# A change to a kernel

A Trainium2 kernel in Tile for eight cores. Each change is traced through the code before it is run; then its result is given, and at the end why.

## The inputs

From the reference program:

~~~python
kernel_name = 'mk_conv_attn_hybrid_d2_conv_nchw128_f0d9c6'
~~~

The reference program's inputs, by name, type and shape, before any split over the cores:

~~~text
x: bfloat16 [4, 128, 64, 64]
L0_conv_Wq: bfloat16 [64, 128]
L0_conv_sq: bfloat16 [64]
L0_conv_bq: bfloat16 [64]
L0_conv_Wk: bfloat16 [64, 128]
L0_conv_sk: bfloat16 [64]
L0_conv_bk: bfloat16 [64]
L0_conv_Wvg: bfloat16 [256, 128]
L0_conv_svg: bfloat16 [256]
L0_conv_bvg: bfloat16 [256]
L0_conv_Wp: bfloat16 [128, 128]
L0_conv_sp: bfloat16 [128]
L0_conv_bp: bfloat16 [128]
L1_attn_W: bfloat16 [128, 128]
L1_attn_b: bfloat16 [128]
L1_ffn_W: bfloat16 [128, 128]
L1_ffn_V: bfloat16 [128, 128]
L1_ffn_gamma: bfloat16 [128]
L1_ffn_beta: bfloat16 [128]
~~~

## The kernel

This version passes the check below. Parts that the changes do not touch are left out, as marked.

~~~python
import contextlib
import ml_dtypes
import numpy as np
import concourse.bass as bass
import concourse.tile as tile
from concourse import mybir
from concourse.libnrt import (
    PhysicalAddress,
    get_dma_mask_from_physical,
    logical_to_physical_core_id,
)
F32 = mybir.dt.float32
BF = mybir.dt.bfloat16
AF = mybir.ActivationFunctionType
ALU = mybir.AluOpType
GROUPS = [list(range(8))]
P = 128
NARMS = 512
SHIFT_B = 64.0
WARM = 6
LCH = 4
SUM_LO = 1e-30
SUM_HI = 1e30
VV_MAX = 1.25
def input_shard_spec():
    return {}
def _target(arm, rank, limit=16):
    lg = arm.logical - arm.logical % 8 + rank
    phys = logical_to_physical_core_id(lg, arm.node_id_4, trn_type="TRN2")
    mask = get_dma_mask_from_physical(arm.pa.phys, phys)
    engines = [e for e in range(16) if mask >> e & 1][:limit]
    assert len(engines) == limit
    pa = PhysicalAddress.from_phys(phys, node_id=arm.node_id_4)
    return pa.pnc, pa.rid, sum(1 << e for e in engines)
def fallback(tc, x, out, *, wqT, wkT, wvgT, wpT, w1, w2, vT, rowt, qk4, ones_bf, mhalf, consts, ident_bf, identg, gam, bet):
    nc = tc.nc
    v, a, pe, gp = nc.vector, nc.scalar, nc.tensor, nc.gpsimd
    X = mybir.AxisListType.X
    ident = consts[:, 0:128]
    with contextlib.ExitStack() as st:
# ... lines 41 to 44 left out
        t2T = big.tile([P, 4, 4096], F32, name="f_t2T")
        x2T = big.tile([P, 4, 4096], BF, name="f_x2T")
        bst = big.tile([P, 128, 6], F32, name="f_bst")
        w2T = big.tile([P, P], BF, name="f_w2T")
        def psum(dt=F32):
            return pss.tile([P, 512 if dt == F32 else 1024], dt, name="fs", tag="fs")
        def rsqrt(dst, var, eps):
            v.tensor_scalar(out=dst, in0=var, scalar1=eps, scalar2=None, op0=ALU.add)
            gp.tensor_tensor(out=dst, in0=dst, in1=mhalf[:, 0:1], op=ALU.pow)
        def layer_norm(src, dst):
            s6 = wk_.tile([P, 6], F32, name="fs6")
            mv = wk_.tile([P, 2], F32, name="fmv")
            rs = wk_.tile([P, 1], F32, name="frs")
            v.bn_stats(out=s6[:], in_=src)
            v.bn_aggr(out=mv[:], in_=s6[:])
            rsqrt(rs[:], mv[:, 1:2], 1e-5)
            v.tensor_scalar(out=dst, in0=src, scalar1=mv[:, 0:1], scalar2=rs[:], op0=ALU.subtract, op1=ALU.mult)
        def transposed(src, dst):
            t = psum(BF)
            pe.transpose(out=t[:, 0:128], in_=src, identity=ident_bf[:])
            v.tensor_copy(out=dst, in_=t[:, 0:128])
        def attend(q, keys, vals):
            m8 = wk_.tile([P, 8], F32, name="fm8")
            for c in range(8):
                s = psum()
                pe.matmul(s[:], lhsT=q, rhs=keys[:, c * 512 : (c + 1) * 512], start=True, stop=True)
                v.tensor_reduce(out=m8[:, c : c + 1], in_=s[:], axis=X, op=ALU.max)
            nm = wk_.tile([P, 1], F32, name="fnm")
            v.tensor_reduce(out=nm[:], in_=m8[:], axis=X, op=ALU.max)
            v.tensor_scalar(out=nm[:], in0=nm[:], scalar1=-1.0, scalar2=None, op0=ALU.mult)
            o = pso.tile([P, 512], F32, name="fo", tag="fo")
            for c in range(8):
                s = psum()
                pe.matmul(s[:], lhsT=q, rhs=keys[:, c * 512 : (c + 1) * 512], start=True, stop=True)
                p = wk_.tile([P, 512], BF, name="fp")
# ... lines 80 to 83 left out
                pT = wk_.tile([P, 512], BF, name="fpT")
                v.tensor_copy(out=pT[:], in_=t[:, 0:512])
                for k in range(4):
                    pe.matmul(
                        o[:, 0:129], lhsT=pT[:, k * 128 : (k + 1) * 128], rhs=vals[:, c * 4 + k, 0:129],
                        start=(c == 0 and k == 0), stop=(c == 7 and k == 3),
                    )
            oc = wk_.tile([P, 129], F32, name="foc")
            v.tensor_copy(out=oc[:], in_=o[:, 0:129])
            r = wk_.tile([P, 1], F32, name="fr")
# ... lines 94 to 96 left out
        with tc.sbuf_pool(name="fbat", bufs=1) as bat:
            xk = bat.tile([P, 4096], BF, name="f_x")
            xn = bat.tile([P, 4096], BF, name="f_xn")
            q2T = xn
            qf = bat.tile([P, 4096], BF, name="f_q")
            kf = bat.tile([P, 4096], BF, name="f_k")
            va = bat.tile([P, 32, 132], BF, name="f_v")
            ga = bat.tile([P, 32, P], BF, name="f_g")
            t1 = bat.tile([P, 32, P], F32, name="f_t1")
            xl = bat.tile([P, 32, 132], BF, name="f_xl")
            gst = bat.tile([P, 8, 6], F32, name="f_gst")
            gm = bat.tile([P, 8], F32, name="f_gm")
            v.memset(va[:], 1.0)
            v.memset(xl[:], 1.0)
            with tc.For_i(0, 4, 1) as b:
# ... lines 112 to 133 left out
                for t in range(32):
# ... lines 135 to 138 left out
                    tmp = wk_.tile([P, P], BF, name="ftmp")
                    a.activation(tmp[:], s[:, 128:256], AF.Tanh, scale=0.5)
                    v.tensor_scalar(out=ga[:, t, :], in0=tmp[:], scalar1=0.25, scalar2=0.25, op0=ALU.mult, op1=ALU.add)
                with tc.For_i(0, 32, 1) as qt:
                    oc, r = attend(qf[0:64, bass.ds(qt * 128, 128)], kf[0:64, :], va)
                    tm = wk_.tile([P, P], BF, name="ftm")
                    v.tensor_scalar(out=tm[:], in0=oc[:, 0:128], scalar1=r[:, 0:1], scalar2=1.0, op0=ALU.mult, op1=ALU.add)
                    v.tensor_tensor(out=tm[:], in0=tm[:], in1=ga[:, bass.ds(qt, 1), :].rearrange("p t c -> p (t c)"), op=ALU.mult)
                    gT = wk_.tile([P, P], BF, name="fgT")
# ... lines 148 to 152 left out
                    tt = wk_.tile([P, P], F32, name="ftt")
                    v.tensor_copy(out=tt[:], in_=y[:, 0:128])
                    v.tensor_copy(out=t1[:, bass.ds(qt, 1), :].rearrange("p t c -> p (t c)"), in_=tt[:])
                    xx = wk_.tile([P, P], BF, name="fxx")
                    layer_norm(tt[:], xx[:])
                    v.tensor_copy(out=xl[:, bass.ds(qt, 1), 0:128].rearrange("p t c -> p (t c)"), in_=xx[:])
                    xT = wk_.tile([P, P], BF, name="fxT")
# ... lines 160 to 163 left out
                with tc.For_i(0, 32, 1) as qt:
                    oc, r = attend(q2T[:, bass.ds(qt * 128, 128)], q2T, xl)
                    t2 = wk_.tile([P, P], F32, name="ft2")
                    v.scalar_tensor_tensor(
                        out=t2[:], in0=oc[:, 0:128], scalar=r[:, 0:1],
                        in1=t1[:, bass.ds(qt, 1), :].rearrange("p t c -> p (t c)"), op0=ALU.mult, op1=ALU.add,
                    )
                    xx = wk_.tile([P, P], BF, name="fxx2")
                    layer_norm(t2[:], xx[:])
                    xT = wk_.tile([P, P], BF, name="fxT2")
                    transposed(xx[:], xT[:])
                    flat = b * 4096 + qt * 128
                    v.tensor_copy(out=x2T[:].rearrange("p b t -> p (b t)")[:, bass.ds(flat, 128)], in_=xT[:])
                    w = psum()
                    pe.matmul(w[:, 0:128], lhsT=w2T[:], rhs=xT[:], start=True, stop=True)
# ... lines 179 to 182 left out
        with tc.sbuf_pool(name="fscan", bufs=1) as sc:
            ys = sc.tile([P, 4097, 4], BF, name="f_ys")
            bn = sc.tile([P, 6], F32, name="f_bn")
            dg = sc.tile([P, P], BF, name="f_dg")
            w2aT = sc.tile([P, P], BF, name="f_w2aT")
# ... lines 188 to 196 left out
            with tc.For_i(0, 4096, 64) as t0:
                wx = wk_.tile([P, 4, 64], BF, name="fwx")
                v.tensor_copy(out=wx[:], in_=x2T[:, :, bass.ds(t0, 64)])
                y = wk_.tile([P, 65, 4], BF, name="fy")
                v.tensor_copy(out=y[:, 0, :], in_=ys[:, bass.ds(t0, 1), :].rearrange("p t b -> p (t b)"))
                for j in range(64):
                    s = psum()
                    pe.matmul(s[:, 0:4], lhsT=w2aT[:], rhs=wx[:, :, j], start=True, stop=False)
                    pe.matmul(s[:, 0:4], lhsT=vT[:], rhs=y[:, j, :], start=False, stop=True)
                    a.activation(y[:, j + 1, :], s[:, 0:4], AF.Sigmoid, bias=bn[:, 4:5])
                v.tensor_copy(out=ys[:, bass.ds(t0 + 1, 64), :], in_=y[:, 1:65, :])
            for b in range(4):
                for c in range(0, 4096, 1024):
                    ob = wk_.tile([P, 1024], BF, name="fob")
                    v.tensor_tensor(out=ob[:], in0=t2T[:, b, c : c + 1024], in1=ys[:, 1 + c : 1025 + c, b], op=ALU.add)
                    nc.sync.dma_start(out=out[b, :, :, :].rearrange("c h w -> c (h w)")[:, c : c + 1024], in_=ob[:])
def kernel(tc, ins, outs):
    nc = tc.nc
# ... lines 215 to 227 left out
    seldram = nc.inline_tensor(np.tile(sel_np.reshape(1, 72), (P, 1)), name="sel_tab")
    outer = contextlib.ExitStack()
    ctx = contextlib.ExitStack()
    with outer, ctx:
# ... lines 232 to 236 left out
        ps_s = ctx.enter_context(tc.psum_pool(name="ps_s", bufs=3))
        ps_o = ctx.enter_context(tc.psum_pool(name="ps_o", bufs=1))
        pid = nc.partition_id()
        batch = pid // 2
        half = pid % 2
        xk = cst.tile([P, 4096], BF, name="xk")
        consts = keep.tile([P, 384], F32, name="consts")
        mhalf0 = cst.tile([P, 1], F32, name="mhalf0")
        v.memset(mhalf0[:], -0.5)
        ident = consts[:, 0:128]
        for i, (piece, eng) in enumerate(((0, nc.sync), (2, nc.scalar), (1, nc.sync), (3, nc.scalar))):
            h0 = half * 32 if piece < 2 else 32 - half * 32
            eng.dma_start(
                out=xk[:, piece * 1024 : (piece + 1) * 1024].rearrange("c (h w) -> c h w", w=64),
                in_=x[bass.ds(batch, 1), :, bass.ds(h0 + (piece % 2) * 16, 16), :].rearrange("b c h w -> c (b h) w"),
            )
        def load(name, src, shape, eng):
            t = (keep if name in ("w1", "w2", "gam", "bet") else cst).tile(shape, BF, name="in_" + name)
            eng.dma_start(out=t[:], in_=src)
            return t
        col = lambda ap: ap.rearrange("(p one) -> p one", one=1)
        row = lambda ap: ap.rearrange("(one p) -> one p", one=1)
        warm = cst.tile([P, 1], F32, name="warm")
        a.activation(warm[:], mhalf0[:], AF.Exp)
        ident_bf = keep.tile([P, P], BF, name="ident_bf")
        rowt = keep.tile([1, 1024], BF, name="rowt")
        def load_row(name, c0, eng):
            n = ins[name].shape[0]
            eng.dma_start(out=rowt[0:1, c0 : c0 + n], in_=row(ins[name]))
# ... lines 266 to 282 left out
        selt = cst.tile([P, 9], F32, name="selt")
        nc.sync.dma_start(out=selt[:], in_=seldram[:, bass.ds(pid * 9, 9)])
        odd = selt[:, 8:9]
        VS = 132
        KVW = 512 + 4 * VS
        ones_bf = keep.tile([P, P], BF, name="ones_bf")
        ones32 = cst.tile([P, P], F32, name="ones32")
        gp.memset(ones32[:], 1.0)
        mhalf = keep.tile([P, 4], F32, name="mhalf")
        wkT = keep.tile([P, 2, P], BF, name="wkT")
        va = cst.tile([P, 32, VS], BF, name="va")
        kv_own = [cst.tile([P, KVW], BF, name=f"kvown{g}") for g in range(4)]
        kv_oth = [cst.tile([P, KVW], BF, name=f"kvoth{g}") for g in range(4)]
        bshift = cst.tile([P, 1], F32, name="bshift")
# ... lines 297 to 301 left out
        for g in range(4):
            gp.memset(kv_own[g][:, 512:].rearrange("p (t c) -> p t c", c=VS)[:, :, 128:VS], 1.0)
        def psum(name, dt=F32):
            return ps_s.tile([P, 1024 if dt == F32 else 2048], dt, name=name, tag="s")
        gst = cst.tile([P, 5, 6], F32, name="gst")
        gacc = cst.tile([P, 4], F32, name="gacc")
        junk = cst.tile([P, 1024], BF, name="junk")
# ... lines 309 to 314 left out
        gmv = cst.tile([P, 2], F32, name="gmv")
# ... lines 316 to 321 left out
        gm = cst.tile([P, 4], F32, name="gm")
# ... lines 323 to 326 left out
        xn = [cst.tile([P, 512], BF, name=f"xn{i}") for i in range(8)]
        def xnorm(i, eng=v):
            eng.tensor_scalar(
                out=xn[i][:], in0=xk[:, i * 512 : (i + 1) * 512],
                scalar1=gm[:, 0:1], scalar2=gm[:, 3:4], op0=ALU.subtract, op1=ALU.mult,
            )
        def xn_tile(t):
            return xn[t // 4][:, (t % 4) * 128 : (t % 4 + 1) * 128]
        qk4 = keep.tile([P, 4], F32, name="qk4")
        bbc = cst.tile([P, 768], F32, name="bbc")
        wqT = keep.tile([P, P], BF, name="wqT")
        wvgT = keep.tile([P, 256], BF, name="wvgT")
        wpT = keep.tile([P, P], BF, name="wpT")
        w2p = keep.tile([P, P], BF, name="w2p")
        w2T = cst.tile([P, P], BF, name="w2T")
        vT = keep.tile([P, P], BF, name="vT")
# ... lines 343 to 350 left out
        for k in range(2):
            c1 = min(1024, 256 + 512 * (k + 1))
            pe.matmul(pb[:, 512 * k : 512 * k + c1 - 256 - 512 * k], lhsT=ones_bf[0:1, :], rhs=rowt[0:1, 256 + 512 * k : c1], start=True, stop=True)
        a.copy(bbc[:], pb[:, 0:768])
# ... lines 355 to 358 left out
        v.tensor_copy(out=qk4[:], in_=pc[:, 0:4])
        v.tensor_scalar(out=qk4[:, 0:3:2], in0=qk4[:, 0:3:2], scalar1=0.125, scalar2=None, op0=ALU.mult)
        v.tensor_tensor(out=wvgT[:], in0=pw[:, 128:384], in1=bbc[:, 256:512], op=ALU.mult)
        qd = [cst.tile([P, 512], BF, name=f"qd{g}") for g in range(4)]
        kp = [cst.tile([P, 512], BF, name=f"kp{i}") for i in range(4)]
        ga = cst.tile([P, 16, P], BF, name="ga")
        def qproj(g):
            t = psum(f"pq{g}")
            pe.matmul(t[:, 0:512], lhsT=wqT[:], rhs=xn[g][:], start=True, stop=True)
            if g == 0:
                a.activation(qd[g][:], t[:, 0:512], AF.Identity, bias=qk4[:, 0:1], scale=qk4[:, 2:3])
                return
            v.tensor_scalar(out=qd[g][:], in0=t[:, 0:512], scalar1=qk4[:, 2:3], scalar2=qk4[:, 0:1], op0=ALU.mult, op1=ALU.add)
        def kproj(i):
            t = psum(f"pk{i}")
            pe.matmul(t[:, 0:512], lhsT=wkT[:, 0, :], rhs=xn[i][:], start=True, stop=False)
            pe.matmul(t[:, 0:512], lhsT=wkT[:, 1, :], rhs=xn[4 + i][:], start=False, stop=True)
            v.tensor_scalar(out=kp[i][:], in0=t[:, 0:512], scalar1=qk4[:, 3:4], scalar2=qk4[:, 1:2], op0=ALU.mult, op1=ALU.add)
        def proj8(name, tiles, w0, pe_bias=False):
            t = psum(name)
            if pe_bias:
                for k in range(2):
                    pe.matmul(
                        t[:, 512 * k : 512 * k + 512].rearrange("p (t c) -> p t c", c=128), lhsT=ones_bf[0:1, :],
                        rhs=rowt[0:1, 256 + w0 : 256 + w0 + 128].unsqueeze(1).to_broadcast([1, 4, 128]), start=True, stop=False, skip_group_check=True,
                    )
            for n, tt in enumerate(tiles):
                pe.matmul(t[:, n * 128 : (n + 1) * 128], lhsT=xn_tile(tt), rhs=wvgT[:, w0 : w0 + 128], start=(n % 4 == 0 and not pe_bias), stop=True, skip_group_check=True)
            if pe_bias:
                return t[:].rearrange("p (t c) -> p t c", c=128)
            h = wr2.tile([P, 8, P], F32, name="hvg")
            v.tensor_tensor(
                out=h[:], in0=t[:].rearrange("p (t c) -> p t c", c=128),
                in1=bbc[:, w0 : w0 + 128].unsqueeze(1).to_broadcast([P, 8, 128]), op=ALU.add,
            )
            return h[:]
        va4 = va[:].rearrange("p (z t) c -> p z t c", z=2)
        def vproj(i):
            h = proj8(f"pv{i}", [4 * i + n for n in range(4)] + [16 + 4 * i + n for n in range(4)], 0, i == 0)
            a.activation(va4[:, :, 4 * i : 4 * i + 4, 0:128], h.rearrange("p (z t) c -> p z t c", z=2), AF.Tanh, scale=0.5)
        def gproj(i):
            h = proj8(f"pg{i}", [8 * i + n for n in range(8)], 128)
            tmp = wr2.tile([P, 8, P], BF, name="gtmp")
            a.activation(tmp[:], h, AF.Tanh, scale=0.5)
            v.tensor_scalar(out=ga[:, 8 * i : 8 * i + 8, :], in0=tmp[:], scalar1=0.25, scalar2=0.25, op0=ALU.mult, op1=ALU.add)
        def wp_weights():
            t = psum("pw3", BF)
            pe.transpose(out=t[:, 0:128], in_=wp[:], identity=ident_bf[:])
            v.tensor_tensor(out=wpT[:], in0=t[:, 0:128], in1=bbc[:, 640:768], op=ALU.mult)
        def late_weights():
            v.tensor_scalar(out=w2p[:], in0=w2[:], scalar1=w2[:, 127:128], scalar2=None, op0=ALU.subtract)
            t = psum("pw4", BF)
            pe.transpose(out=t[:, 128:256], in_=w2p[:], identity=ident_bf[:])
            pe.transpose(out=t[:, 256:384], in_=vv[:], identity=ident_bf[:])
            v.tensor_copy(out=w2T[:], in_=t[:, 128:256])
            v.tensor_copy(out=vT[:], in_=t[:, 256:384])
            t = psum("pvv")
            pe.matmul(t[:, 0:128], lhsT=vv[:], rhs=vv[:], start=True, stop=True)
            v.tensor_reduce(out=vflag[:], in_=t[:, 0:128], axis=mybir.AxisListType.X, op=ALU.add, apply_absolute_value=True)
            v.tensor_scalar(out=vflag[:], in0=vflag[:], scalar1=VV_MAX, scalar2=None, op0=ALU.is_gt)
            v.tensor_scalar(out=identg[:], in0=ident, scalar1=gam[:, 0:1], scalar2=None, op0=ALU.mult)
        bcol = cst.tile([P, P], BF, name="bcol")
        gp.memset(bcol[:], 0.0)
        identg = keep.tile([P, P], F32, name="identg")
        sums = cst.tile([P, 32], F32, name="sums")
        vflag = cst.tile([P, 1], F32, name="vflag")
        flag_mine = cst.tile([P, 2], F32, name="flag_mine")
        flag_all = cst.tile([P, 8, 2], F32, name="flag_all")
        SW = 9 + WARM // 2
        stat_mine = cst.tile([P, SW], F32, name="stat_mine")
        gp.memset(stat_mine[:], 0.0)
        stat_all = cst.tile([P, 8, SW], F32, name="stat_all")
        outg = [cst.tile([P, 8, 512], BF, name=f"outg{g}") for g in range(4)]
        t1 = cst.tile([P, 16, P], F32, name="t1")
        t2T = cst.tile([P, 2048], F32, name="t2T")
        x2T = cst.tile([P, 8 + 2048], BF, name="x2T")
        gp.memset(x2T[:], 1.0)
        bst = cst.tile([P, 6, 6], F32, name="bst")
        shared = [t[:] for t in kv_oth] + [stat_all[:], flag_all[:]] + [t[:] for t in outg]
        cc = ctx.enter_context(tc.collective(replica_groups=GROUPS, shared_outs=shared, sems=11))
        def rsqrt_ln(src4, st, mv, rs, eps):
            n = len(src4)
            for s in range(n):
                v.bn_stats(out=st[:, s, :], in_=src4[s])
            for s in range(n):
                v.bn_aggr(out=mv[:, s, :], in_=st[:, s, :])
            v.tensor_scalar(out=rs[:, 0:n], in0=mv[:, 0:n, 1], scalar1=eps, scalar2=None, op0=ALU.add)
            gp.tensor_tensor(out=rs[:, 0:n], in0=rs[:, 0:n], in1=mhalf[:, 0:n], op=ALU.pow)
        def layer_norm(src4, eps, dst4):
            st = wrk.tile([P, 4, 6], F32, name="lnst")
            mv = wrk.tile([P, 4, 2], F32, name="lnmv")
            rs = wrk.tile([P, 4], F32, name="lnrs")
            rsqrt_ln(src4, st, mv, rs, eps)
            for s in range(len(src4)):
                v.tensor_scalar(out=dst4[s], in0=src4[s], scalar1=mv[:, s, 0:1], scalar2=rs[:, s : s + 1], op0=ALU.subtract, op1=ALU.mult)
        def epi_a(g, o):
            oc = wrk.tile([P, 4, VS], F32, name="oc")
            for h in range(2):
                v.tensor_copy(out=oc[:, 2 * h : 2 * h + 2, 0:129], in_=o[h][:, 0 : 2 * VS].rearrange("p (t c) -> p t c", c=VS)[:, :, 0:129])
            gp.tensor_copy(out=sums[:, 4 * g : 4 * g + 4], in_=oc[:, :, 128])
            rs = wrk.tile([P, 4], F32, name="rsa")
            gt = wrk.tile([P, 4, P], BF, name="gated")
            tm = wrk.tile([P, 4, P], BF, name="tma")
            v.reciprocal(out=rs[:], in_=oc[:, :, 128])
            for s in range(4):
                v.tensor_scalar(out=tm[:, s, :], in0=oc[:, s, 0:128], scalar1=rs[:, s : s + 1], scalar2=1.0, op0=ALU.mult, op1=ALU.add)
            v.tensor_tensor(out=gt[:], in0=tm[:], in1=ga[:, g * 4 : g * 4 + 4, :], op=ALU.mult)
            yield
            yield
            tp = psum(f"tpa{g}", BF)
            for s in range(4):
                pe.transpose(out=tp[:, s * 128 : (s + 1) * 128], in_=gt[:, s, :], identity=ident_bf[:])
            gT = wrk.tile([P, 512], BF, name="gT")
            v.tensor_copy(out=gT[:], in_=tp[:, 0:512])
            yield
            y = psum(f"ya{g}")
            for s in range(4):
                tt = g * 4 + s
                os_ = y[:, s * 128 : (s + 1) * 128]
                pe.matmul(os_, lhsT=xk[:, tt * 128 : (tt + 1) * 128], rhs=ident_bf[:], start=(s == 0), stop=False, skip_group_check=True)
                pe.matmul(os_, lhsT=gT[:, s * 128 : (s + 1) * 128], rhs=wpT[:], start=False, stop=True, skip_group_check=True)
            v.tensor_tensor(
                out=t1[:, g * 4 : g * 4 + 4, :], in0=y[:, 0:512].rearrange("p (t c) -> p t c", c=128),
                in1=bbc[:, 512:640].unsqueeze(1).to_broadcast([P, 4, 128]), op=ALU.add,
            )
            kv = kv_own[g]
            vv_ = kv[:, 512:].rearrange("p (t c) -> p t c", c=VS)
            layer_norm([t1[:, g * 4 + s, :] for s in range(4)], 1e-5, [vv_[:, s, 0:128] for s in range(4)])
            yield
            yield
            yield
            tp = psum(f"tpb{g}", BF)
            for s in range(4):
                pe.transpose(out=tp[:, s * 128 : (s + 1) * 128], in_=vv_[:, s, 0:128], identity=ident_bf[:])
            xT = wrk.tile([P, 512], BF, name="xT")
            v.tensor_copy(out=xT[:], in_=tp[:, 0:512])
            yield
            q = psum(f"qb{g}")
            pe.matmul(q[:, 0:512], lhsT=w1[:], rhs=xT[:], start=True, stop=True)
            v.tensor_copy(out=kv[:, 0:512], in_=q[:, 0:512])
            for arm in tc.SwitchCoreId([mybir.EngineType.Pool], n=NARMS):
                pnc, rid, mask = _target(arm, (arm.logical % 8) ^ 1)
                cc.remote_dma(kv_oth[g][:], kv[:], remote_sem=cc.sems[g], pid=pnc, routing_id=rid, dma_engine_mask=mask)
            cc.wait_inc(cc.sems[g], 16, acquire=[kv_oth[g][:]])
            yield
        def epi_b(g, o, subs, slot):
            n = len(subs)
            s0 = g * 4 + subs[0]
            c0 = s0 * 128
            rs = wrk.tile([P, 4], F32, name="rsb")
            t2 = wrk.tile([P, 4, P], F32, name="t2")
            if n == 1:
                ov, den = o[0][:, 0:128].unsqueeze(1), o[0][:, 128:129]
                v.tensor_copy(out=sums[:, 16 + s0 : 17 + s0], in_=den)
            else:
                oc = wrk.tile([P, 4, VS], F32, name="oc")
                m = n // len(o)
                for h in range(len(o)):
                    v.tensor_copy(out=oc[:, m * h : m * h + m, 0:129], in_=o[h][:, 0 : m * VS].rearrange("p (t c) -> p t c", c=VS)[:, :, 0:129])
                ov, den = oc[:, :, 0:128], oc[:, 0:n, 128]
                gp.tensor_copy(out=sums[:, 16 + s0 : 16 + s0 + n], in_=den)
            v.reciprocal(out=rs[:, 0:n], in_=den)
            for s in range(n):
                v.scalar_tensor_tensor(out=t2[:, s, :], in0=ov[:, s, :], scalar=rs[:, s : s + 1], in1=t1[:, s0 + s, :], op0=ALU.mult, op1=ALU.add)
            x2 = wrk.tile([P, 4, P], BF, name="x2")
            st = wrk.tile([P, 4, 6], F32, name="lnst")
            mv = wrk.tile([P, 4, 2], F32, name="lnmv")
            rl = wrk.tile([P, 4], F32, name="lnrs")
            rsqrt_ln([t2[:, s, :] for s in range(n)], st, mv, rl, 1e-5)
            def transpose_t2():
                tq = psum(f"tpd{s0}")
                for s in range(n):
                    pe.transpose(out=tq[:, s * 128 : (s + 1) * 128], in_=t2[:, s, :], identity=ident)
                v.tensor_copy(out=t2T[:, c0 : c0 + n * 128], in_=tq[:, 0 : n * 128])
            if n > 1:
                transpose_t2()
            for s in range(n):
                v.tensor_scalar(out=x2[:, s, :], in0=t2[:, s, :], scalar1=mv[:, s, 0:1], scalar2=rl[:, s : s + 1], op0=ALU.subtract, op1=ALU.mult)
            yield
            yield
            tp = psum(f"tpc{s0}", BF)
            for s in range(n):
                pe.transpose(out=tp[:, s * 128 : (s + 1) * 128], in_=x2[:, s, :], identity=ident_bf[:])
            v.tensor_copy(out=x2T[0:127, WARM + c0 : WARM + c0 + n * 128], in_=tp[0:127, 0 : n * 128])
            yield
            wx = psum(f"wx{s0}")
            pe.matmul(wx[:, 0 : n * 128], lhsT=w2T[:], rhs=x2T[:, WARM + c0 : WARM + c0 + n * 128], start=True, stop=True)
            v.bn_stats(out=bst[:, slot, :] if slot < 6 else stat_mine[:, 3:9], in_=wx[:, 0 : n * 128])
            yield
            if n == 1:
                transpose_t2()
            yield
        pend = []
        def advance(n=1):
            for _ in range(n):
                for it in list(pend):
                    try:
                        next(it)
                    except StopIteration:
                        pend.remove(it)
        def front_a(g, j):
            s = psum(f"sa{g}_{j}")
            for k in range(2):
                r = slice(64 * k, 64 * k + 64)
                pe.matmul(s[:, k * 512 : (k + 1) * 512], lhsT=kp[j // 4][r, (j % 4) * 128 : (j % 4 + 1) * 128], rhs=qd[g][r, :], start=True, stop=True)
            p = ptp.tile([P, 1024], BF, name="pa", tag="p")
            a.activation(p[:], s[:], AF.Exp)
            return p
        def kv_tile(i):
            src = (kv_own, kv_oth)[i // 4 % 2][i // 8]
            s = i % 4
            return src[:, s * 128 : (s + 1) * 128], src[:, 512 + s * VS : 512 + s * VS + 129]
        def front_b(g, j):
            s = psum(f"sb{g}_{j}")
            for k in range(2):
                pe.matmul(s[:, k * 512 : (k + 1) * 512], lhsT=kv_tile(2 * j + k)[0], rhs=kv_own[g][:, 0:512], start=True, stop=True)
            p = ptp.tile([P, 1024], BF, name="pb", tag="p")
            a.activation(p[:], s[:], AF.Exp, bias=bshift[:, 0:1])
            return p
        def new_o(nm):
            return [ps_o.tile([P, 512], F32, name=f"o{h}{nm}", tag=f"o{h}") for h in range(2)]
        def av(o, p, vt, first, last):
            for s in range(4):
                pe.matmul(
                    o[s // 2][:, (s % 2) * VS : (s % 2) * VS + 129], lhsT=p[:, s * 128 : (s + 1) * 128], rhs=vt,
                    start=(first and s % 2 == 0), stop=last, skip_group_check=True,
                )
        def keep_warm(n, rhs, tag, lhsT=ones_bf):
            t = ps_o.tile([P, 512], F32, name="idle" + tag, tag="o0")
            for _ in range(n):
                pe.matmul(t[:, 0 : rhs.free_size()], lhsT=lhsT[:], rhs=rhs, start=True, stop=True)
        probs = {}
        xnorm(0, v)
        xnorm(4, v)
        qproj(0)
        kproj(0)
        fronts_a = [(g, j) for g in range(4) for j in range(16)]
        nfa = 0
        def run_a(upto):
            nonlocal nfa
            while nfa < min(upto, 64):
                probs[("a",) + fronts_a[nfa]] = front_a(*fronts_a[nfa])
                nfa += 1
        with tc.manual_schedule(engines={mybir.EngineType.PE}):
            run_a(2)
            xnorm(1)
            xnorm(5)
            xnorm(3, gp)
            xnorm(7, gp)
            xnorm(2)
            xnorm(6)
            vproj(0)
            kproj(1)
            run_a(4)
            hooks = {
                (0, 0): [lambda: kproj(2)],
                (0, 1): [lambda: vproj(1)],
                (0, 2): [lambda: kproj(3)],
                (0, 3): [lambda: vproj(2)],
                (0, 4): [lambda: qproj(1)],
                (0, 5): [lambda: vproj(3)],
                (0, 7): [lambda: gproj(0)],
                (1, 0): [wp_weights],
                (1, 4): [lambda: qproj(2)],
                (1, 6): [lambda: gproj(1)],
                (2, 4): [lambda: qproj(3)],
                (3, 2): [late_weights],
            }
            for g in range(4):
                o = new_o(f"a{g}")
                for b in range(8):
                    run_a(16 * g + 2 * b + 6)
                    for h in hooks.get((g, b), ()):
                        h()
                    for j in (2 * b, 2 * b + 1):
                        p = probs.pop(("a", g, j))
                        for k in range(2):
                            av(o, p[:, k * 512 : (k + 1) * 512], va[:, 16 * k + j, 0:129], j == 0 and k == 0, j == 15 and k == 1)
                    if g < 3 or b < 7:
                        advance()
                pend.append(epi_a(g, o))
        LEAD = 17
        fronts = [(g, j) for g in range(4) for j in range(16)]
        nf = 0
        def run_fronts(upto):
            nonlocal nf
            while nf < min(upto, len(fronts)):
                probs[("b",) + fronts[nf]] = front_b(*fronts[nf])
                nf += 1
        run_fronts(2)
        for g in range(3):
            o = new_o(f"b{g}")
            for j in range(16):
                n = g * 16 + j
                lead = 2 + min(n * 15 // 44, LEAD - 2)
                run_fronts(n + 1 + lead)
                p = probs.pop(("b", g, j))
                for k in range(2):
                    av(o, p[:, k * 512 : (k + 1) * 512], kv_tile(2 * j + k)[1], j == 0 and k == 0, j == 15 and k == 1)
                advance(2 if g == 0 else (j % 2))
            pend.append(epi_b(g, o, [0, 1, 2, 3], g))
        run_fronts(64)
        for s in range(4):
            o = ps_o.tile([P, 512], F32, name=f"ol{s}", tag=f"o{s % 2}")
            for i in range(32):
                p = probs["b", 3, i // 2]
                pe.matmul(
                    o[:, 0:129], lhsT=p[:, (i % 2) * 512 + s * 128 : (i % 2) * 512 + (s + 1) * 128], rhs=kv_tile(i)[1],
                    start=(i == 0), stop=(i == 31),
                )
                if i % 8 == 7:
                    advance()
            pend.append(epi_b(3, [o], [s], 3 + s))
        keep_warm(20, kv_own[0][:, 0:128], "t0")
        while pend:
            advance()
        keep_warm(24, x2T[:, WARM + 1920 : WARM + 2048], "t1")
        bmv = cst.tile([P, 2], F32, name="bmv")
        v.bn_aggr(out=bmv[:], in_=bst[:].rearrange("p a b -> p (a b)"))
        v.memset(stat_mine[:, 0:1], 1920.0)
        v.tensor_copy(out=stat_mine[:, 1:2], in_=bmv[:, 0:1])
        v.tensor_scalar(out=stat_mine[:, 2:3], in0=bmv[:, 1:2], scalar1=1920.0, scalar2=None, op0=ALU.mult)
        v.tensor_copy(out=stat_mine[0:127, 9:SW].bitcast(BF), in_=x2T[0:127, 2048 : 2048 + WARM])
        cc.remote_dma_broadcast_einops(stat_all[:], stat_mine[:], remote_sem=cc.sems[4], repeat="R p f -> S p R f")
        cc.wait_inc(cc.sems[4], 16, acquire=[stat_all[:]])
        bsum = cst.tile([P, 8], F32, name="bsum")
        w2aT = cst.tile([P, P], BF, name="w2aT")
        dg = cst.tile([P, P], BF, name="dg")
        v.bn_aggr(out=bsum[:, 0:2], in_=stat_all[:, :, 0:9])
        v.tensor_scalar(out=bsum[:, 2:3], in0=bsum[:, 1:2], scalar1=1e-5, scalar2=None, op0=ALU.add)
        gp.tensor_tensor(out=bsum[:, 3:4], in0=bsum[:, 2:3], in1=mhalf[:, 0:1], op=ALU.pow)
        v.tensor_scalar(out=dg[:], in0=identg[:], scalar1=bsum[:, 3:4], scalar2=None, op0=ALU.mult)
        pwa = psum("pwa")
        pe.matmul(pwa[:, 0:128], lhsT=w2p[:], rhs=dg[:], start=True, stop=False)
        v.tensor_scalar(out=bsum[:, 4:5], in0=gam[:], scalar1=bsum[:, 3:4], scalar2=-1.0, op0=ALU.mult, op1=ALU.mult)
        v.scalar_tensor_tensor(out=bcol[:, 127:128], in0=bsum[:, 0:1], scalar=bsum[:, 4:5], in1=bet[:], op0=ALU.mult, op1=ALU.add)
        pe.matmul(pwa[:, 0:128], lhsT=bcol[:], rhs=ident_bf[:], start=False, stop=True)
        v.tensor_copy(out=w2aT[:], in_=pwa[:, 0:128])
        hx = cst.tile([P, WARM, 8], F32, name="hx")
        v.tensor_tensor(
            out=hx[:], in0=stat_all[:, :, 9:SW].bitcast(BF).rearrange("p r f -> p f r"),
            in1=selt[:, 0:8].unsqueeze(1).to_broadcast([P, WARM, 8]), op=ALU.mult,
        )
        with nc.allow_low_precision("one summand is nonzero"):
            v.tensor_reduce(out=x2T[0:127, 0:WARM], in_=hx[0:127, :, :], axis=mybir.AxisListType.X, op=ALU.add)
        fl = cst.tile([P, 32], F32, name="fl")
        v.tensor_scalar(out=fl[:], in0=sums[:], scalar1=SUM_LO, scalar2=SUM_HI, op0=ALU.max, op1=ALU.min)
        v.tensor_tensor(out=fl[:], in0=fl[:], in1=sums[:], op=ALU.not_equal)
        v.tensor_reduce(out=flag_mine[:, 0:1], in_=fl[:], axis=mybir.AxisListType.X, op=ALU.max)
        v.tensor_copy(out=flag_mine[:, 1:2], in_=vflag[:])
        cc.remote_dma_broadcast_einops(flag_all[:], flag_mine[:], remote_sem=cc.sems[10], repeat="R p f -> S p R f")
        cc.wait_inc(cc.sems[10], 16, acquire=[flag_all[:]])
        NB = 512 // LCH
        y = []
        for blk in range(4):
            t = wrk.tile([P, NB], BF, name=f"y{blk}", tag=f"y{blk}")
            gp.memset(t[:], 0.5)
            y.append(t)
        x2v = x2T[:].rearrange("p (t l) -> p t l", l=LCH)
        rbig = [psum(f"rn{i}") for i in range(3)]
        rlast = new_o("rn")
        rslots = [[t[:, h * 512 : h * 512 + NB] for h in range(2)] for t in rbig] + [[t[:, 0:NB] for t in rlast]]
        def step(blk, st):
            s = rslots[blk][st % 2]
            c0 = blk * NB + st // LCH
            pe.matmul(s, lhsT=w2aT[:], rhs=x2v[:, c0 : c0 + NB, st % LCH], start=True, stop=False)
            pe.matmul(s, lhsT=vT[:], rhs=y[blk][:], start=False, stop=True)
            yn = wrk.tile([P, NB], BF, name=f"y{blk}", tag=f"y{blk}")
            a.activation(yn[:], s, AF.Sigmoid)
            if blk == 0 and st < WARM and (WARM - 1 - st) % LCH == 0:
                cf = (WARM - 1 - st) // LCH
                v.tensor_scalar(out=yn[:, cf : cf + 1], in0=yn[:, cf : cf + 1], scalar1=odd[:, 0:1], scalar2=None, op0=ALU.mult)
            y[blk] = yn
            if st >= WARM:
                j = st - WARM
                tview = t2T[:, blk * 512 : (blk + 1) * 512].rearrange("p (t l) -> p t l", l=LCH)[:, :, j]
                oview = outg[blk][:, 0, :].rearrange("p (t l) -> p t l", l=LCH)[:, :, j]
                (gp if blk == 3 else v).tensor_tensor(out=oview, in0=tview, in1=yn[:], op=ALU.add)
        pieces = [(0, 0, 256), (0, 256, 256), (1, 0, 512), (2, 0, 512), (3, 0, 512)]
        def finish():
            engs = [mybir.EngineType.Pool, mybir.EngineType.SP, mybir.EngineType.Activation]
            qs = (nc.sync, nc.scalar)
            rows = out.rearrange("b c (z h) w -> b c z (h w)", z=2)
            for arm in tc.SwitchCoreId(engs, n=NARMS):
                r = arm.logical % 8
                if r == 0:
                    for blk in range(4):
                        qs[blk % 2].dma_start(out=rows[0, :, 0, 512 * blk : 512 * blk + 512], in_=outg[blk][:, 0, :])
                    for i, (blk, c0, n) in enumerate(pieces):
                        cc.wait_inc(cc.sems[5 + i], 56, acquire=[outg[blk][:, 1:8, c0 : c0 + n]])
                        t0 = 512 * blk + c0
                        qs[i % 2].dma_start(out=rows[0, :, 1, t0 : t0 + n], in_=outg[blk][:, 1, c0 : c0 + n])
                        for b in range(1, 4):
                            qs[(b + i) % 2].dma_start(out=rows[b, :, :, t0 : t0 + n], in_=outg[blk][:, 2 * b : 2 * b + 2, c0 : c0 + n])
                else:
                    for i, (blk, c0, n) in enumerate(pieces):
                        pnc, rid, mask = _target(arm, 0, 8)
                        cc.remote_dma(outg[blk][:, r, c0 : c0 + n], outg[blk][:, 0, c0 : c0 + n], remote_sem=cc.sems[5 + i], pid=pnc, routing_id=rid, dma_engine_mask=mask)
        E = mybir.EngineType
        with tc.manual_schedule(engines={E.PE, E.Activation, E.DVE, E.Pool, E.SP}):
            for st in range(WARM + LCH):
                for blk in range(4):
                    step(blk, st)
            finish()
            fsum = cst.tile([P, 1], F32, name="fsum")
            fint = cst.tile([P, 1], mybir.dt.int32, name="fint")
            v.tensor_reduce(out=fsum[:], in_=flag_all[:].rearrange("p r f -> p (r f)"), axis=mybir.AxisListType.X, op=ALU.add)
            pf = psum("pf")
            pe.matmul(pf[:, 0:1], lhsT=ones32[:], rhs=fsum[:], start=True, stop=True)
            v.tensor_copy(out=fint[:], in_=pf[:, 0:1])
            unsafe = nc.values_load(fint[0:1, 0:1], min_val=0, max_val=4096)
        ctx.close()
# ... lines 771 to 776 left out
~~~

## The check

Each version is built for the chip and then run in the instruction-level simulator with its race detector on. The run must end, and the outputs must be finite and agree with the reference within bounds. A version can fail by a data race, a semaphore race, a deadlock, NaN or inf, wrong values, a read of memory that it has not written, or a refusal by the build. The simulator fills memory that was never written with NaN and refuses most reads of bytes that still belong to an earlier tile. Tile gives a tile its slot at its first write; tiles of one tag take their slots in the order in which the code first writes them, while other ready work may be reordered; a deadlock over slots is found when the kernel is built.

## Change 1, to the kernel above

~~~diff
--- before.py
+++ after.py
@@ -451,6 +451,9 @@
             rsqrt_ln(src4, st, mv, rs, eps)
             for s in range(len(src4)):
                 v.tensor_scalar(out=dst4[s], in0=src4[s], scalar1=mv[:, s, 0:1], scalar2=rs[:, s : s + 1], op0=ALU.subtract, op1=ALU.mult)
+        def wait(steps):
+            for _ in range(steps):
+                yield
         def epi_a(g, o):
             oc = wrk.tile([P, 4, VS], F32, name="oc")
             for h in range(2):
@@ -463,14 +466,13 @@
             for s in range(4):
                 v.tensor_scalar(out=tm[:, s, :], in0=oc[:, s, 0:128], scalar1=rs[:, s : s + 1], scalar2=1.0, op0=ALU.mult, op1=ALU.add)
             v.tensor_tensor(out=gt[:], in0=tm[:], in1=ga[:, g * 4 : g * 4 + 4, :], op=ALU.mult)
-            yield
-            yield
+            yield from wait(3 if g < 3 else 1)
             tp = psum(f"tpa{g}", BF)
             for s in range(4):
                 pe.transpose(out=tp[:, s * 128 : (s + 1) * 128], in_=gt[:, s, :], identity=ident_bf[:])
             gT = wrk.tile([P, 512], BF, name="gT")
             v.tensor_copy(out=gT[:], in_=tp[:, 0:512])
-            yield
+            yield from wait(1)
             y = psum(f"ya{g}")
             for s in range(4):
                 tt = g * 4 + s
@@ -484,15 +486,13 @@
             kv = kv_own[g]
             vv_ = kv[:, 512:].rearrange("p (t c) -> p t c", c=VS)
             layer_norm([t1[:, g * 4 + s, :] for s in range(4)], 1e-5, [vv_[:, s, 0:128] for s in range(4)])
-            yield
-            yield
-            yield
+            yield from wait(5 if g < 3 else 4)
             tp = psum(f"tpb{g}", BF)
             for s in range(4):
                 pe.transpose(out=tp[:, s * 128 : (s + 1) * 128], in_=vv_[:, s, 0:128], identity=ident_bf[:])
             xT = wrk.tile([P, 512], BF, name="xT")
             v.tensor_copy(out=xT[:], in_=tp[:, 0:512])
-            yield
+            yield from wait(1)
             q = psum(f"qb{g}")
             pe.matmul(q[:, 0:512], lhsT=w1[:], rhs=xT[:], start=True, stop=True)
             v.tensor_copy(out=kv[:, 0:512], in_=q[:, 0:512])
@@ -500,7 +500,6 @@
                 pnc, rid, mask = _target(arm, (arm.logical % 8) ^ 1)
                 cc.remote_dma(kv_oth[g][:], kv[:], remote_sem=cc.sems[g], pid=pnc, routing_id=rid, dma_engine_mask=mask)
             cc.wait_inc(cc.sems[g], 16, acquire=[kv_oth[g][:]])
-            yield
         def epi_b(g, o, subs, slot):
             n = len(subs)
             s0 = g * 4 + subs[0]
@@ -531,23 +530,21 @@
                     pe.transpose(out=tq[:, s * 128 : (s + 1) * 128], in_=t2[:, s, :], identity=ident)
                 v.tensor_copy(out=t2T[:, c0 : c0 + n * 128], in_=tq[:, 0 : n * 128])
             if n > 1:
+                yield from wait(4)
                 transpose_t2()
             for s in range(n):
                 v.tensor_scalar(out=x2[:, s, :], in0=t2[:, s, :], scalar1=mv[:, s, 0:1], scalar2=rl[:, s : s + 1], op0=ALU.subtract, op1=ALU.mult)
-            yield
-            yield
+            yield from wait(4)
             tp = psum(f"tpc{s0}", BF)
             for s in range(n):
                 pe.transpose(out=tp[:, s * 128 : (s + 1) * 128], in_=x2[:, s, :], identity=ident_bf[:])
             v.tensor_copy(out=x2T[0:127, WARM + c0 : WARM + c0 + n * 128], in_=tp[0:127, 0 : n * 128])
-            yield
+            yield from wait(1)
             wx = psum(f"wx{s0}")
             pe.matmul(wx[:, 0 : n * 128], lhsT=w2T[:], rhs=x2T[:, WARM + c0 : WARM + c0 + n * 128], start=True, stop=True)
             v.bn_stats(out=bst[:, slot, :] if slot < 6 else stat_mine[:, 3:9], in_=wx[:, 0 : n * 128])
-            yield
             if n == 1:
                 transpose_t2()
-            yield
         pend = []
         def advance(n=1):
             for _ in range(n):
@@ -634,45 +631,57 @@
                         p = probs.pop(("a", g, j))
                         for k in range(2):
                             av(o, p[:, k * 512 : (k + 1) * 512], va[:, 16 * k + j, 0:129], j == 0 and k == 0, j == 15 and k == 1)
-                    if g < 3 or b < 7:
                         advance()
                 pend.append(epi_a(g, o))
-        LEAD = 17
-        fronts = [(g, j) for g in range(4) for j in range(16)]
-        nf = 0
-        def run_fronts(upto):
-            nonlocal nf
-            while nf < min(upto, len(fronts)):
-                probs[("b",) + fronts[nf]] = front_b(*fronts[nf])
-                nf += 1
-        run_fronts(2)
-        for g in range(3):
-            o = new_o(f"b{g}")
-            for j in range(16):
-                n = g * 16 + j
-                lead = 2 + min(n * 15 // 44, LEAD - 2)
-                run_fronts(n + 1 + lead)
-                p = probs.pop(("b", g, j))
-                for k in range(2):
-                    av(o, p[:, k * 512 : (k + 1) * 512], kv_tile(2 * j + k)[1], j == 0 and k == 0, j == 15 and k == 1)
-                advance(2 if g == 0 else (j % 2))
-            pend.append(epi_b(g, o, [0, 1, 2, 3], g))
-        run_fronts(64)
-        for s in range(4):
-            o = ps_o.tile([P, 512], F32, name=f"ol{s}", tag=f"o{s % 2}")
-            for i in range(32):
-                p = probs["b", 3, i // 2]
-                pe.matmul(
-                    o[:, 0:129], lhsT=p[:, (i % 2) * 512 + s * 128 : (i % 2) * 512 + (s + 1) * 128], rhs=kv_tile(i)[1],
-                    start=(i == 0), stop=(i == 31),
-                )
-                if i % 8 == 7:
+                advance()
+            LEAD = 17
+            fronts = [(g, j) for g in range(4) for j in range(16)]
+            nf = 0
+            def run_fronts(upto):
+                nonlocal nf
+                while nf < min(upto, len(fronts)):
+                    probs[("b",) + fronts[nf]] = front_b(*fronts[nf])
+                    nf += 1
+            run_fronts(2)
+            for g in range(3):
+                o = new_o(f"b{g}")
+                for j in range(16):
+                    n = g * 16 + j
+                    run_fronts(n + 3 + min(max(0, n - 6) * 15 // 38, LEAD - 2))
+                    p = probs.pop(("b", g, j))
+                    for k in range(2):
+                        av(o, p[:, k * 512 : (k + 1) * 512], kv_tile(2 * j + k)[1], j == 0 and k == 0, j == 15 and k == 1)
                     advance()
-            pend.append(epi_b(3, [o], [s], 3 + s))
-        keep_warm(20, kv_own[0][:, 0:128], "t0")
-        while pend:
-            advance()
-        keep_warm(24, x2T[:, WARM + 1920 : WARM + 2048], "t1")
+                pend.append(epi_b(g, o, [0, 1, 2, 3], g))
+                advance()
+            run_fronts(64)
+            oa = psum("ol03")
+            ob = new_o("l")
+            ol = [oa[:, 0:512], ob[0][:], ob[1][:], oa[:, 512:1024]]
+            def last(s, i0, i1):
+                for i in range(i0, i1):
+                    p = probs["b", 3, i // 2]
+                    pe.matmul(
+                        ol[s][:, 0:129], lhsT=p[:, (i % 2) * 512 + s * 128 : (i % 2) * 512 + (s + 1) * 128], rhs=kv_tile(i)[1],
+                        start=(i == 0), stop=(i == 31),
+                    )
+                    if i % 8 == 7:
+                        advance()
+                if i1 == 32:
+                    pend.append(epi_b(3, [ol[s]], [s], 3 + s))
+                    advance()
+            last(0, 0, 24)
+            last(1, 0, 24)
+            last(0, 24, 32)
+            last(1, 24, 32)
+            last(2, 0, 32)
+            last(3, 0, 32)
+            while len(pend) > 1:
+                advance()
+            keep_warm(36, kv_own[0][:, 0:128], "t0")
+            while pend:
+                advance()
+            keep_warm(48, x2T[:, WARM + 1920 : WARM + 2048], "t1")
         bmv = cst.tile([P, 2], F32, name="bmv")
         v.bn_aggr(out=bmv[:], in_=bst[:].rearrange("p a b -> p (a b)"))
         v.memset(stat_mine[:, 0:1], 1920.0)
~~~

### Trace

1. Hunks in order.
 - A helper `wait(steps)` is added. It is a generator that yields `steps` times.
 - `epi_a`: the gaps become 3/1/5/1 yields for g<3 and 1/1/4/1 for g=3, and the last yield is gone.
 - `epi_b`: for n>1, four yields now precede `transpose_t2()`. Then come 4 and 1, and the trailing yields are gone.
 - Phase a: `advance()` now sits in the `for j` body, and one more follows each append.
 - Phase b moves inside `manual_schedule(engines={PE})`, with a new lead formula and one advance per j.
 - Tail: accumulators 0 and 3 go into one "s" tile `oa` (two banks), 1 and 2 into `new_o("l")` (tags o0, o1). `keep_warm` counts become 36 and 48.

2. Is the indentation of `advance()` sound? It has 24 columns, and the `for j in (2 * b, 2 * b + 1):` body also has 24. So each g gives 16 calls, plus one after the append. `yield from wait(...)` only delegates, and `advance` catches the end through `except StopIteration`.

3. Calls needed by `epi_a`, g<3.
 - Call 1 runs the copies of `o` up to `gt`; calls 2 and 3 are idle.
 - Call 4 does tpa, and call 5 does ya and the layer norm.
 - Calls 6 to 9 are idle, call 10 does tpb, and call 11 does q, the remote DMA and `cc.wait_inc`.
 - Call 1 falls right after the append, so call 11 falls at j=9 of the next g. Each one ends before the next is appended.
 - `wpT` for epi_a(0) is read at call 5 (g=1, j=3). `wp_weights` runs at hook (1,0), ahead of that.
 - `ga[8:16]` comes from hook (1,6), and epi_a(2) starts after g=2. Both inputs are written first.

4. epi_a(3) has fewer yields.
 - Call 1 follows the append; call 2 (tpa) is at phase b j=0; call 3 (ya, norm) is at j=1.
 - Call 7 (tpb) is at j=5. Call 8 (`v.tensor_copy(out=kv[:, 0:512]...)`, send and wait) is at j=6, after that trip's av.
 - The question is whether a front reads `kv_own[3]` before this in code order. `kv_tile` gives `i // 8` = j//4 and `i // 4 % 2` = (j//2)%2. So fronts 12 and 13 read `kv_own[3]`, and 14 and 15 read `kv_oth[3]`.
 - The bound is n+3+min(max(0,n-6)*15//38, 15). n=0: 3. n=6: 9, last front 8. n=8: 11. n=9: 12+1=13, so front 12 is issued at n=9. n=11: 14+1=15, so front 14 is issued at n=11.
 - Both lie after j=6. Fronts 8 to 11 need group 2, which is complete at g=3, j=9 of phase a. No front precedes its writer.

5. Can the in-order PE queue form a cycle between the two partner cores? Before send 3, PE must pass fronts 0 to 8 and the av trips 0 to 6. Of the partner's data these use `kv_oth[0]` (j=2,3) and `kv_oth[1]` (j=6). The partner sends those in its own phase a, where it waits for none of the other core's data. `kv_oth[3]` is first wanted at n=11, after both sends are issued. The chain has no cycle. `wait_inc(cc.sems[g], 16, acquire=...)` and the incrementing DMA are unchanged, so no semaphore gains a second incrementer.

6. Probability tiles, tag "p"; the pool line is left out.
 - Old and new peaks are compared by hand. Old n=44: 44+1+2+15=62. New n=44: 44+3+15=62. Live tiles are 44..61, or 18, in both.
 - n=46: 64 in both, 18 live. n=47: all 64, 17 live. The tail keeps 48..63, or 16.
 - At small n the new bound is no higher: n=10 gives 14 now, against 13+3=16 before.
 - Now PE order is fixed, so front 61 precedes av 44. With 18 slots, p 61 needs only p 43's release, and that av is already past. With 17 slots, the exp of 61 waits for av 44, but av 44 does not wait for that exp. The count therefore closes without knowing the unseen line exactly, unless the pool were much smaller.

7. PSUM "s": three slots of two banks; `oa` holds one for the whole tail.
 - Tile takes slots from a free pool, so the other two serve tpd, tpc and wx.
 - epi_b(2) takes ten calls: call 1 after the append, 2 to 4 in last(0,0,24), 5 to 7 in last(1,0,24) with tpd at 5, 8 in last(0,24,32), 9 (tpc) at the next append, and 10 (wx) in last(1,24,32).
 - epi_b(3,s) takes six: tpc at 5, wx and tpd at 6.
 - Each of these tiles is emptied by a VectorE instruction that depends on earlier PE work only, so PE never waits on something behind itself. `oa` itself is released by epi_b(3,3)'s first segment, and nothing before that needs a third slot.

8. Accumulators in the tail.
 - `oa[:, 0:512]` is one 2 KiB bank and `oa[:, 512:1024]` the next. The Trainium skill's PSUM page says `first_mm` clears bits only in the bank that holds the output.
 - last(0) pauses at i=24 while last(1) starts in the o0 bank, and last(0) resumes with start=False. The bits of its bank were cleared only by its own i=0. The sum stays right.
 - Region 3 starts after region 0 has stopped at i=31 and lies in another bank, so VectorE reading region 0 does not meet PE's writes there.
 - o0 and o1 last held group 2. epi_b(2)'s copies are emitted by the advance after its append, before last(1).

9. Operands and names: `ol[s][:, 0:129]` slices an access pattern, as `vv_[:, s, 0:128]` does. `o[0][:, 0:128].unsqueeze(1)` gives `ov` its three dims. `scalar_tensor_tensor` has one PSUM input, `ov`, and takes `t1` and `rs` from SBUF. No new operand is illegal.

10. Work tiles with longer lives; the `wrk` pool line is left out.
 - epi_b(2)'s `t2`, `mv` and `rl` last until call 5, before epi_b(3,0) starts.
 - epi_b(3,0) and (3,1) overlap. (3,0)'s last transposes fall at the third advance of last(2), and (3,1)'s first PE work falls at the fourth. Even a single slot per tag would let PE go on.
 - (3,1) ends in the same advance in which (3,2) starts, and it comes first in `pend`. So does (3,2) before (3,3).

11. Tail drain: after last(3), `pend` holds only (3,3), so `while len(pend) > 1` does nothing. `keep_warm` t0 takes o0 after epi_b(3,1) has read `ob[0]`. Five more advances finish (3,3), writing `x2T`, `stat_mine[:, 3:9]` and `t2T`, all emitted before t1 and the statistics read them. Row 127 of `x2T` still comes from the memset. The sample count is 3·512+3·128=1920, matching the constant.

12. Weighing: no fault appears in the printed lines. The riskiest new access is the interleaved accumulation into `oa` while it holds a slot. It is closed by the separate banks in `ol = [oa[:, 0:512], ob[0][:], ob[1][:], oa[:, 512:1024]]` and by free-pool slots. The remaining risk is a slot deadlock through the unseen pool sizes. The forecast is that it should pass.

Verdict before the run: it passes the check (chance of passing: 84 in 100).

### Result

The version passed the check.

## Why change 1 passed

A near version read memory that it had not written, or went out of bounds:

~~~text
concourse.bass_interp.WorkerFailure: Worker process crashed during simulation: 3 (exit code 1), 4 (exit code 1)
Worker 3 raised RuntimeError: Attempt to read data for sbuf tensor kvown3_173 (id: 30) accessed memory that's uninitialized
(The other workers' errors are in this exception's `raised`, and on stderr.)
~~~

From that version to this one:

~~~diff
--- before.py
+++ after.py
@@ -467,5 +467,5 @@
                 v.tensor_scalar(out=tm[:, s, :], in0=oc[:, s, 0:128], scalar1=rs[:, s : s + 1], scalar2=1.0, op0=ALU.mult, op1=ALU.add)
             v.tensor_tensor(out=gt[:], in0=tm[:], in1=ga[:, g * 4 : g * 4 + 4, :], op=ALU.mult)
-            yield from wait(3)
+            yield from wait(3 if g < 3 else 1)
             tp = psum(f"tpa{g}", BF)
             for s in range(4):
@@ -487,5 +487,5 @@
             vv_ = kv[:, 512:].rearrange("p (t c) -> p t c", c=VS)
             layer_norm([t1[:, g * 4 + s, :] for s in range(4)], 1e-5, [vv_[:, s, 0:128] for s in range(4)])
-            yield from wait(5)
+            yield from wait(5 if g < 3 else 4)
             tp = psum(f"tpb{g}", BF)
             for s in range(4):
@@ -648,5 +648,5 @@
                 for j in range(16):
                     n = g * 16 + j
-                    run_fronts(n + 3 + min(n * 15 // 44, LEAD - 2))
+                    run_fronts(n + 3 + min(max(0, n - 6) * 15 // 38, LEAD - 2))
                     p = probs.pop(("b", g, j))
                     for k in range(2):
~~~

The place that could most easily have broken is `front_b` reading `kv_own[3][:, 0:512]` before `epi_a(3)` has filled it. Tile derives dependencies from the order in which the code issues accesses, so a read issued first waits for no later write.

With `wait(3 if g < 3 else 1)` and `wait(5 if g < 3 else 4)`, `v.tensor_copy(out=kv[:, 0:512], in_=q[:, 0:512])` is in call 8, at phase b j=6. The bound `n + 3 + min(max(0, n - 6) * 15 // 38, LEAD - 2)` gives 11 at n=8 and 13 at n=9. Front 12, the first to use `kv_own[3]`, is therefore issued at n=9.

The near version waits 3 and 5, so the copy is in call 11, at j=9. Its bound `n * 15 // 44` gives 11+2=13 at n=8, so front 12 comes one trip before the copy. The message names `kvown3_173` as uninitialized. Those K columns are the likely bytes, since the memset covers only columns from 512 on. By the counts, the shorter waits alone would already suffice (not run).

The kernel before the change also issued front 12 at n=8. There `advance(2 if g == 0 else (j % 2))` brought the copy to call 8 at j=3. The order of the read and the copy is counted from the code; the failure comes from the message.

On a chip. No chip run of this version is shown, and a pass in the simulator leaves that open.

The trace in hindsight. Step 4 decided it: it asks whether a front reads `kv_own[3]` before the copy, and its counts hold (copy at j=6, front 12 at n=9, front 14 at n=11). One detail is short: step 5 gives only j=6 for `kv_oth[1]`, but front 7, one of its fronts 0 to 8, reads it too; the conclusion stands, since the partner sends that buffer in phase a. Step 12 names the interleaved accumulation into `oa` as the riskiest access, while the near version broke at the place that step 4 had closed. Steps 6 and 10 rested on left-out pool lines, and step 7 on Tile taking any free slot. The pass settles the doubt about a slot deadlock, which would have been found when the kernel is built.

To carry over. When a change moves generator steps or alters a lookahead bound, recount the trip that issues each buffer's last write and the trip that issues the first read of it. In Tile a read must come later in code order than the writes of the bytes that it is to see, unless those writes belong to an earlier trip of a `For_i` loop.
